# Rescheduling the running |x| maximum search and the second-phase scale setup in the first, attention-only pass on the Vector engine

A Trainium2 kernel in raw Bass, reviewed for correctness before it was run.

## The reference

~~~python
import numpy as np
import jax
import jax.numpy as jnp
def _softmax(x, axis=-1):
    return jax.nn.softmax(x, axis=axis)
def _gelu(x):
    return jax.nn.gelu(x, approximate=True)
def _silu(x):
    return jax.nn.silu(x)
def _sigmoid(x):
    return jax.nn.sigmoid(x)
def _layernorm(x, axis=-1, eps=1e-05):
    m = jnp.mean(x, axis=axis, keepdims=True)
    v = jnp.var(x, axis=axis, keepdims=True)
    return (x - m) / jnp.sqrt(v + eps)
def _scatter_add(tgt, idx, src, axis=0):
    return tgt.at[idx].add(src)
def _segment_sum(src, seg, n):
    return jax.ops.segment_sum(src, seg, n)
kernel_name = 'mk_seq_postln_d1_jaxref_r4_a609ce'
def setup_inputs(seed: int=0):
    np.random.seed(seed)
    _w = jnp.asarray
    def _L0_attn_setup():
        import jax, jax.numpy as jnp
        import numpy as np
        EMB = 512
        HEADS = 16
        HEAD_DIM = EMB // HEADS
        MIN_WINDOW = 64
        MAX_WINDOW = 64
        ROPE_BASE = 10000.0
        def _rotate_half(t):
            x1 = t[..., ::2]
            x2 = t[..., 1::2]
            return jnp.stack((-x2, x1), axis=-1).reshape(t.shape)
        def _rope_tables(seq_len, dtype):
            inv_freq = 1.0 / ROPE_BASE ** (jnp.arange(0, HEAD_DIM, 2, dtype=jnp.float32) / HEAD_DIM)
            pos = jnp.arange(seq_len, dtype=jnp.float32)
            freqs = jnp.outer(pos, inv_freq)
            emb = jnp.concatenate([freqs, freqs], axis=-1)
            return (jnp.cos(emb)[None, None].astype(dtype), jnp.sin(emb)[None, None].astype(dtype))
        def _forward(x, w_qkv, w_out, w_c1, w_c2):
            B, S, _ = x.shape
            scale = HEAD_DIM ** (-0.5)
            qkv = x @ w_qkv.T
            qkv = qkv.reshape(B, S, 3, HEADS, HEAD_DIM).transpose(2, 0, 3, 1, 4)
            q, k, v = (qkv[0], qkv[1], qkv[2])
            cos, sin = _rope_tables(S, x.dtype)
            q = q * cos + _rotate_half(q) * sin
            k = k * cos + _rotate_half(k) * sin
            scores = jnp.einsum('bhqd,bhkd->bhqk', q, k) * scale
            var = jnp.var(x.reshape(B, -1), axis=1, ddof=1)
            var_norm = jax.nn.sigmoid(var * 10.0 - 5.0)
            x_mean = x.mean(axis=1)
            hidden = jax.nn.silu(x_mean @ w_c1.T)
            learned = jax.nn.sigmoid(hidden @ w_c2.T)[:, 0]
            complexity = (var_norm + learned) / 2.0
            window_f = MIN_WINDOW + complexity * (MAX_WINDOW - MIN_WINDOW)
            window = window_f.mean().astype(jnp.int32)
            window = jnp.maximum(jnp.minimum(window, S), MIN_WINDOW)
            pos = jnp.arange(S)
            rel = pos[:, None] - pos[None, :]
            keep = (rel >= 0) & (rel < window)
            scores = jnp.where(keep[None, None], scores, -jnp.inf)
            attn = jax.nn.softmax(scores, axis=-1)
            out = jnp.einsum('bhqk,bhkd->bhqd', attn, v)
            out = out.transpose(0, 2, 1, 3).reshape(B, S, EMB)
            return out @ w_out.T
        key = jax.random.key(seed)
        ks = jax.random.split(key, 5)
        B, S = (2, 512)
        x = jax.random.normal(ks[0], (B, S, EMB), dtype=jnp.float32)
        w_qkv = jax.random.normal(ks[1], (3 * EMB, EMB), dtype=jnp.float32) * EMB ** (-0.5)
        w_out = jax.random.normal(ks[2], (EMB, EMB), dtype=jnp.float32) * EMB ** (-0.5)
        w_c1 = jax.random.normal(ks[3], (EMB // 4, EMB), dtype=jnp.float32) * 0.1 * EMB ** (-0.5)
        w_c2 = jax.random.normal(ks[4], (1, EMB // 4), dtype=jnp.float32) * 0.1 * (EMB // 4) ** (-0.5)
        return {'x': x, 'w_qkv': w_qkv, 'w_out': w_out, 'w_c1': w_c1, 'w_c2': w_c2}
    _L0_attn_in = _L0_attn_setup()
    def _L0_ffn_setup():
        import jax, jax.numpy as jnp
        import numpy as np
        HIDDEN = 512
        INTER = 2048
        B, S = (4, 256)
        def _qmatmul(x, w_int8, scale):
            y = jnp.einsum('bsh,ho->bso', x, w_int8.astype(x.dtype))
            return y * scale
        key = jax.random.key(seed)
        ks = jax.random.split(key, 7)
        x = jax.random.normal(ks[0], (B, S, HIDDEN), dtype=jnp.float32)
        w_gate = jax.random.randint(ks[1], (HIDDEN, INTER), -128, 128, dtype=jnp.int32).astype(jnp.int8)
        w_up = jax.random.randint(ks[2], (HIDDEN, INTER), -128, 128, dtype=jnp.int32).astype(jnp.int8)
        w_down = jax.random.randint(ks[3], (INTER, HIDDEN), -128, 128, dtype=jnp.int32).astype(jnp.int8)
        s_gate = jax.random.uniform(ks[4], (INTER,), dtype=jnp.float32) * 0.02 + 0.001
        s_up = jax.random.uniform(ks[5], (INTER,), dtype=jnp.float32) * 0.02 + 0.001
        s_down = jax.random.uniform(ks[6], (HIDDEN,), dtype=jnp.float32) * 0.02 + 0.001
        return {'x': x, 'w_gate': w_gate, 'w_up': w_up, 'w_down': w_down, 's_gate': s_gate, 's_up': s_up, 's_down': s_down}
    _L0_ffn_in = _L0_ffn_setup()
    _d = {'L0_attn_x': _L0_attn_in['x'], 'L0_attn_w_qkv': _L0_attn_in['w_qkv'], 'L0_attn_w_out': _L0_attn_in['w_out'], 'L0_attn_w_c1': _L0_attn_in['w_c1'], 'L0_attn_w_c2': _L0_attn_in['w_c2'], 'L0_ffn_w_gate': _L0_ffn_in['w_gate'], 'L0_ffn_w_up': _L0_ffn_in['w_up'], 'L0_ffn_w_down': _L0_ffn_in['w_down'], 'L0_ffn_s_gate': _L0_ffn_in['s_gate'], 'L0_ffn_s_up': _L0_ffn_in['s_up'], 'L0_ffn_s_down': _L0_ffn_in['s_down']}
    _x0 = _d['L0_attn_x']
    _d['L0_attn_x'] = jax.random.normal(jax.random.fold_in(jax.random.key(seed), 1), (1, 4096, 512), dtype=_x0.dtype)
    del _x0
    return _d
def reference(L0_attn_x, L0_attn_w_qkv, L0_attn_w_out, L0_attn_w_c1, L0_attn_w_c2, L0_ffn_w_gate, L0_ffn_w_up, L0_ffn_w_down, L0_ffn_s_gate, L0_ffn_s_up, L0_ffn_s_down):
    def _L0_attn_ref(x, w_qkv, w_out, w_c1, w_c2):
        import jax, jax.numpy as jnp
        import numpy as np
        EMB = 512
        HEADS = 16
        HEAD_DIM = EMB // HEADS
        MIN_WINDOW = 64
        MAX_WINDOW = 64
        ROPE_BASE = 10000.0
        def _rotate_half(t):
            x1 = t[..., ::2]
            x2 = t[..., 1::2]
            return jnp.stack((-x2, x1), axis=-1).reshape(t.shape)
        def _rope_tables(seq_len, dtype):
            inv_freq = 1.0 / ROPE_BASE ** (jnp.arange(0, HEAD_DIM, 2, dtype=jnp.float32) / HEAD_DIM)
            pos = jnp.arange(seq_len, dtype=jnp.float32)
            freqs = jnp.outer(pos, inv_freq)
            emb = jnp.concatenate([freqs, freqs], axis=-1)
            return (jnp.cos(emb)[None, None].astype(dtype), jnp.sin(emb)[None, None].astype(dtype))
        def _forward(x, w_qkv, w_out, w_c1, w_c2):
            B, S, _ = x.shape
            scale = HEAD_DIM ** (-0.5)
            qkv = x @ w_qkv.T
            qkv = qkv.reshape(B, S, 3, HEADS, HEAD_DIM).transpose(2, 0, 3, 1, 4)
            q, k, v = (qkv[0], qkv[1], qkv[2])
            cos, sin = _rope_tables(S, x.dtype)
            q = q * cos + _rotate_half(q) * sin
            k = k * cos + _rotate_half(k) * sin
            scores = jnp.einsum('bhqd,bhkd->bhqk', q, k) * scale
            var = jnp.var(x.reshape(B, -1), axis=1, ddof=1)
            var_norm = jax.nn.sigmoid(var * 10.0 - 5.0)
            x_mean = x.mean(axis=1)
            hidden = jax.nn.silu(x_mean @ w_c1.T)
            learned = jax.nn.sigmoid(hidden @ w_c2.T)[:, 0]
            complexity = (var_norm + learned) / 2.0
            window_f = MIN_WINDOW + complexity * (MAX_WINDOW - MIN_WINDOW)
            window = window_f.mean().astype(jnp.int32)
            window = jnp.maximum(jnp.minimum(window, S), MIN_WINDOW)
            pos = jnp.arange(S)
            rel = pos[:, None] - pos[None, :]
            keep = (rel >= 0) & (rel < window)
            scores = jnp.where(keep[None, None], scores, -jnp.inf)
            attn = jax.nn.softmax(scores, axis=-1)
            out = jnp.einsum('bhqk,bhkd->bhqd', attn, v)
            out = out.transpose(0, 2, 1, 3).reshape(B, S, EMB)
            return out @ w_out.T
        return _forward(x, w_qkv, w_out, w_c1, w_c2)
    def _L0_ffn_ref(x, w_gate, w_up, w_down, s_gate, s_up, s_down):
        import jax, jax.numpy as jnp
        import numpy as np
        HIDDEN = 512
        INTER = 2048
        B, S = (4, 256)
        def _qmatmul(x, w_int8, scale):
            y = jnp.einsum('bsh,ho->bso', x, w_int8.astype(x.dtype))
            return y * scale
        gate = jax.nn.silu(_qmatmul(x, w_gate, s_gate))
        up = _qmatmul(x, w_up, s_up)
        fuse = gate * up
        return _qmatmul(fuse, w_down, s_down)
    x = L0_attn_x
    x = _layernorm(x + _L0_attn_ref(x, L0_attn_w_qkv, L0_attn_w_out, L0_attn_w_c1, L0_attn_w_c2), axis=-1)
    x = _layernorm(x + _L0_ffn_ref(x, L0_ffn_w_gate, L0_ffn_w_up, L0_ffn_w_down, L0_ffn_s_gate, L0_ffn_s_up, L0_ffn_s_down), axis=-1)
    return x
_drawn_inputs = setup_inputs
def setup_inputs(seed=0):
    import zlib
    import numpy as np
    out = dict(_drawn_inputs(seed))
    spreads = {}
    factors = {}
    for name, (base, spread) in spreads.items():
        noise = np.random.default_rng([zlib.crc32(name.encode()), seed]).standard_normal(out[name].shape)
        drawn = base * np.exp(spread * noise) if base else spread * noise
        out[name] = jnp.asarray(drawn.astype(out[name].dtype))
    for name, factor in factors.items():
        out[name] = (out[name] * factor).astype(out[name].dtype)
    return out
~~~

## The kernel before

This version passed the check below.

Parts that the change does not touch are left out, as marked.

~~~python
from contextlib import ExitStack
import concourse.bass as bass
from concourse import mybir
F32 = mybir.dt.float32
F16 = mybir.dt.float16
BF16 = mybir.dt.bfloat16
I32 = mybir.dt.int32
ALU = mybir.AluOpType
ACT = mybir.ActivationFunctionType
AX = mybir.AxisListType
P = 128
EMB = 512
HEADS = 16
HEAD_DIM = EMB // HEADS
HALF = HEAD_DIM // 2
WINDOW = 64
INTER = 2048
EPS = 1e-5
SCALE = float(HEAD_DIM) ** -0.5
KC = EMB // P
TILE = 512
NB = TILE // P
HG = 4
NG = HEADS // HG
STEPS = NB * NG
X1_SCALE = 2.0 ** 10
MASKED = -(2.0 ** 120)
EXPONENT_BITS = 0x7F800000
SPLIT_FROM = 2
SEARCHED = (2, 3, 3)
SEARCH_FROM = 10
TURN_AT = 7
assert STEPS == INTER // P and WINDOW * 2 == P
def done(kind, instruction):
    instruction.then_inc(kind[0], 1)
def wait(kind, eng, tile, n):
    sem, per_tile = kind
    value = tile * per_tile + (n + 1)
    if isinstance(value, int) and value <= 0:
        return
    eng.wait_ge(sem, value)
def free_view(ap, dims, offset=0):
    return bass.AP(ap.tensor, ap.offset + offset, [list(ap.ap[0])] + [list(d) for d in dims])
def build(nc, x, xT, w_qkvT, w_outT, w_gate, w_up, w_down, s_gate, s_up, s_down, rope, mask_mid, mask_first,
          eye, out):
    I8 = mybir.dt.int8
    w_gate, w_up, w_down = (w.bitcast(I8) for w in (w_gate, w_up, w_down))
    S = x.shape[0]
    NT = S // TILE
    ctx = ExitStack()
    with ctx:
        def sb(name, shape, dt):
            return ctx.enter_context(nc.sbuf_tensor(name, shape, dt))
        def sem(name):
            return ctx.enter_context(nc.semaphore(name))
        wqkv = sb("wqkv", [P, KC, 3 * EMB], F32)
        wout = sb("wout", [P, KC, EMB], F32)
        wg = sb("wg", [P, KC, INTER], F16)
        wu = sb("wu", [P, KC, INTER], F16)
        wd = sb("wd", [P, STEPS, EMB], F16)
        eye32 = sb("eye32", [P, P], F32)
        eye16 = sb("eye16", [P, P], F16)
        mask_tile = sb("mask_tile", [P, P], BF16)
        mask_start = sb("mask_start", [P, P], BF16)
        sdown = sb("sdown", [P, EMB], F32)
        tanh_scale = sb("tanh_scale", [P, STEPS], F32)
        fuse_scale = sb("fuse_scale", [P, STEPS], F32)
        largest = sb("largest", [P, 4], F32)
        power = sb("power", [P, 4], F32)
        part_max = sb("part_max", [P, 2], F32)
        half_max = sb("half_max", [P, 2 * S // TILE - 1], F32)
        qk_scale = sb("qk_scale", [P, 2, 4], F32)
        carry_scale = sb("carry_scale", [P, 1], F32)
        fuse_inv = sb("fuse_inv", [P, 1], F32)
        wait_taker = sb("wait_taker", [P, 1], F32)
        half_power = sb("half_power", [P, 1], F32)
        xT_sb = sb("xT_sb", [P, 2, KC, P], F32)
        tables = sb("tables", [P, NB, 4, HALF], F32)
        qkT = sb("qkT", [P, 2 * NB + 1, HEADS, P], F16)
        v_own = sb("v_own", [P, NB, EMB], F32)
        v_cross = sb("v_cross", [P, NB + 1, EMB], F32)
        probs = sb("probs", [P, HG, P], F32)
        probsT = sb("probsT", [P, HG, P], F32)
        row_sum = sb("row_sum", [P, 2, HG], F32)
        inv_sum = sb("inv_sum", [P, 2, HG], F32)
        x1 = sb("x1", [P, NB, EMB], F32)
        x1T = sb("x1T", [P, 2, KC, TILE], F16)
        fuse = sb("fuse", [P, STEPS, 2, TILE], F16)
        ffn_tmp = sb("ffn_tmp", [P, 2, TILE], F32)
        y = sb("y", [P, 2, EMB], F32)
        row_max = sb("row_max", [P, 2, HG], F32)
        neg_max = sb("neg_max", [P, 2, HG], F32)
        stats = sb("stats", [P, 2, 6], F32)
        mean_var = sb("mean_var", [P, 2, 4], F32)
        rstd = sb("rstd", [P, 2], F32)
        x_rows = x1T[:, :, :, :].rearrange("p a k t -> p (a k t)").bitcast(F32).rearrange("p (b n) -> p b n", b=NB)
        fuse32 = fuse[:, :, :, :].rearrange("p s a t -> p (s a t)").bitcast(F32)
        ROPE_AT, SPLIT_AT = 8, 12
        rope_t = [fuse32[:, (ROPE_AT + i) * EMB:(ROPE_AT + i + 1) * EMB] for i in range(4)]
        split_at = SPLIT_AT * 2 * TILE
        qk_split = fuse[:, :, :, :].rearrange("p s a t -> p (s a t)")[:, split_at:split_at + 2 * HEADS * P]\
            .rearrange("p (z h r d) -> p z h r d", z=2, h=HEADS, r=4)
        x1_split = qkT[:, 2:4, :, :].rearrange("p s h c -> p (s h c)").rearrange("p (b z n) -> p b z n", b=NB, z=2)
        bank = [ctx.enter_context(nc.psum_tensor(f"bank{i}", [P, 512], F32)) for i in range(8)]
        bank32 = [b[:, :] for b in bank]
        bank16 = [b[:, :].bitcast(F16) for b in bank]
        S_BANK, PT_BANK, T_BANK, O_BANK = 4, 5, 6, 7
        TURN_BANKS = (PT_BANK, T_BANK, O_BANK, PT_BANK)
        def ev(name, per_tile):
            return sem(name), per_tile
        v_done = ev("v_done", NB)
        qk_done = ev("qk_done", NB)
        x1_turned = ev("x1_turned", NB)
        qk_turned = ev("qk_turned", STEPS)
        scores_done = ev("scores_done", STEPS)
        probs_turned = ev("probs_turned", STEPS)
        pv_done = ev("pv_done", STEPS)
        gate_done = ev("gate_done", STEPS)
        up_done = ev("up_done", STEPS)
        down_done = ev("down_done", NB)
        proj_done = ev("proj_done", NB)
        v_kept = ev("v_kept", NB)
        x1T_kept = ev("x1T_kept", NB)
        qk_high = ev("qk_high", 4 * NB)
        fuse_high = ev("fuse_high", STEPS)
        qkT_kept_s = ev("qkT_kept_s", 2 * (NB - 1))
        exp_done = ev("exp_done", 2 * STEPS)
        tanh_done = ev("tanh_done", STEPS)
        probsT_kept = ev("probsT_kept", STEPS)
        x1_high = ev("x1_high", NB)
        o_kept = ev("o_kept", NB)
        k_carried = ev("k_carried", 1)
        tables_scaled = ev("tables_scaled", 1)
        even_read = ev("even_read", 1)
        rope_read = ev("rope_read", NB)
        rope_done = ev("rope_done", NB)
        qk_low = ev("qk_low", NB)
        qkT_kept_v = ev("qkT_kept_v", 2 * (NB - 1) + NG)
        max_done = ev("max_done", STEPS)
        bias_done = ev("bias_done", STEPS)
        gated = ev("gated", STEPS)
        fused = ev("fused", STEPS)
        fuse_low = ev("fuse_low", STEPS)
        sum_inverted = ev("sum_inverted", 2 * STEPS)
        probs_ready = ev("probs_ready", 2 * STEPS)
        down_read = ev("down_read", NB)
        ln2_chain = ev("ln2_chain", 5 * NB)
        y_ready = ev("y_ready", NB)
        proj_read = ev("proj_read", NB)
        ln1_chain = ev("ln1_chain", 4 * NB)
        x1_ready = ev("x1_ready", NB)
        x1_low = ev("x1_low", NB)
        rstd2 = ev("rstd2", NB)
        rstd1 = ev("rstd1", NB)
        xT_in = [sem(f"xT_in{i}") for i in range(2)]
        tables_in = sem("tables_in")
        rows_in = sem("rows_in")
        y_moved = [sem(f"y_moved{i}") for i in range(2)]
        wout_in, wffn_in, const_in, sdown_in = sem("wout_in"), sem("wffn_in"), sem("const_in"), sem("sdown_in")
        wqkv_in = [sem(f"wqkv_in{i}") for i in range(3)]
        setup = sem("setup")
        SETUP_MAXIMA, SETUP_ALL = 5, 24
        pool_setup = sem("pool_setup")
        consts_ready = sem("consts_ready")
        wg32, wu32 = (w[:, :, :].rearrange("p k n -> p (k n)").bitcast(F32) for w in (wg, wu))
        x1_flat = x1[:, :, :].rearrange("p b n -> p (b n)")
        PART = NB * EMB
        stage = [wg32[:, 0:PART], wg32[:, PART:2 * PART], wu32[:, 0:PART], wu32[:, PART:2 * PART],
                 fuse32[:, 0:PART], fuse32[:, PART:2 * PART], x1_flat]
        assert len(stage) == NT - 1 and 2 * PART <= ROPE_AT * EMB
        stage_in = [sem(f"stage_in{i}") for i in range(NT - 1)]
        halves_searched = sem("halves_searched")
        HALVES = 2 * (NT - 1)
        assert sum(SEARCHED) + STEPS - SEARCH_FROM >= HALVES
        raw_const = y[:, :, :].rearrange("p a n -> p (a n)")
        s_raw = ffn_tmp[:, 0, 0:2 * STEPS]
        def tile_rows(a):
            return x[bass.ds(a * TILE, TILE), :].rearrange("(b p) n -> p b n", p=P)
        def wait_qkT(eng, a, j, m):
            if j == NB - 1:
                wait(qkT_kept_v, eng, a, 2 * j + m)
            else:
                wait(qkT_kept_s if m % 2 else qkT_kept_v, eng, a, 2 * j + m // 2)
        def turned_qk(j, m):
            b = T_BANK if j == NB - 1 else TURN_BANKS[m]
            q_slot, k_slot = j, 2 * NB - 1 - j
            dst = free_view(qkT[:, q_slot, HG * m, :], [[(k_slot - q_slot) * HEADS * P, 2], [1, HG * P]])
            return dst, bank16[b].rearrange("p (z c) -> p z c", z=2)
        def probs_place(s, ffn):
            return probs[:, :, :] if ffn or s % 2 == 0 else ffn_tmp[:, 1, :].rearrange("p (h c) -> p h c", h=HG)
        def pt_bank(s, ffn):
            return PT_BANK if ffn or s % 2 == 0 else 1
        def probsT_place(s, ffn):
            return probsT[:, :, :] if ffn or s % 2 == 0 else ffn_tmp[:, 0, :].rearrange("p (h c) -> p h c", h=HG)
        def proj_bank(j, ffn):
            return 2 + j % 2 if ffn or j < 2 else j - 2
        def x1_bank(j, attn):
            return O_BANK if attn else (O_BANK, T_BANK, S_BANK, PT_BANK)[j]
        def score_bank(s, ffn):
            return S_BANK if ffn or s % 2 == 0 else 0
        def bodies(eng, body):
            body(0, True, False)
            with eng.Fori(1, NT) as t:
                body(t, True, True)
            body(NT, False, True)
        block = ctx.enter_context(nc.Block())
        @block.sync
        def _(sp):
            def load_xT(a, j):
                wait(qk_done, sp, a, j - 2)
                src = xT.rearrange("(k p) s -> p k s", p=P)[:, :, bass.ds(a * TILE + j * P, P)]
                sp.dma_start(xT_sb[:, j % 2, :, :], src).then_inc(xT_in[j % 2], 16)
            def load_wqkv(part):
                cols = slice(part * EMB, (part + 1) * EMB)
                sp.dma_start(wqkv[:, :, cols], w_qkvT.rearrange("(k p) n -> p k n", p=P)[:, :, cols])\
                    .then_inc(wqkv_in[part], 16)
            def load_stage(which):
                for i in which:
                    dst = stage[i].rearrange("p (b n) -> p b n", b=NB)
                    sp.dma_start(dst, tile_rows(i + 1)).then_inc(stage_in[i], 16)
            load_wqkv(2)
            def body(t, attn, ffn):
                if not attn:
                    return
                a = t
                load_xT(a, 0)
                if not ffn:
                    for src, dst in ((s_gate, s_raw[:, 0:STEPS]), (s_up, s_raw[:, STEPS:2 * STEPS]),
                                     (mask_first, raw_const[:, 2 * P:3 * P])):
                        sp.dma_start(dst, src).then_inc(const_in, 16)
                    sp.dma_start(x_rows, tile_rows(0)).then_inc(rows_in, 16)
                    load_wqkv(0)
                    load_wqkv(1)
                load_xT(a, 1)
                if ffn:
                    wait(rope_read, sp, a - 1, NB - 1)
                src = rope[bass.ds(a * TILE, TILE), :].rearrange("(b p) c -> p b c", p=P)
                sp.dma_start(tables[:, :, :, :].rearrange("p b c i -> p b (c i)"), src).then_inc(tables_in, 16)
                if not ffn:
                    load_stage(range(0, 3))
                load_xT(a, 2)
                if not ffn:
                    load_stage(range(3, 5))
                load_xT(a, 3)
                if ffn:
                    wait(up_done, sp, t - 1, STEPS - 1)
                    sp.dma_start(x_rows, tile_rows(a)).then_inc(rows_in, 16)
                else:
                    load_stage(range(5, NT - 1))
                    sp.dma_start(wout[:, :, :], w_outT.rearrange("(k p) n -> p k n", p=P)).then_inc(wout_in, 16)
                    sp.dma_start(sdown[:, :], s_down.to_broadcast([P, EMB])).then_inc(sdown_in, 16)
            bodies(sp, body)
        @block.gpsimd
        def _(pool):
            pool.dma_start(raw_const[:, 0:P], eye).then_inc(y_moved[0], 16)
            pool.dma_start(raw_const[:, P:2 * P], mask_mid).then_inc(y_moved[1], 16)
            pool.memset(half_power[:, :], -0.5).then_inc(pool_setup, 1)
            pool.wait_ge(setup, SETUP_MAXIMA)
            pool.partition_all_reduce(power[:, 0:3], largest[:, 0:3], P, bass.bass_isa.ReduceOp.absmax)\
                .then_inc(pool_setup, 1)
            pool.dma_start(wd[:, :, :], w_down.rearrange("(s p) n -> p s n", p=P)).then_inc(wffn_in, 16)
            pool.wait_ge(halves_searched, HALVES + 1)
            pool.partition_all_reduce(power[:, 3:4], largest[:, 3:4], P, bass.bass_isa.ReduceOp.absmax)\
                .then_inc(pool_setup, 1)
            pool.wait_ge(pool_setup, 3)
            pool.dma_start(wg[:, :, :], w_gate.rearrange("(k p) n -> p k n", p=P)).then_inc(wffn_in, 16)
            pool.dma_start(wu[:, :, :], w_up.rearrange("(k p) n -> p k n", p=P)).then_inc(wffn_in, 16)
            def body(t, attn, ffn):
                if ffn:
# ... lines 270 to 288 left out
        def _(pe):
# ... lines 290 to 372 left out
            def body(t, attn, ffn):
                a, f = t, t - 1
                for j in range(NB):
                    if attn:
# ... lines 377 to 379 left out
                        else:
                            wait(v_kept, pe, a, j - 1)
                        if j == 0 and not ffn:
                            pe.wait_ge(wqkv_in[2], 16)
                        done(v_done, qkv(j, 2, bank32[S_BANK]))
# ... lines 385 to 398 left out
                    if attn:
# ... lines 400 to 403 left out
                        for part in range(2):
                            if j == 0 and not ffn:
                                pe.wait_ge(wqkv_in[part], 16)
                            last = qkv(j, part, bank32[2 * (j % 2) + part])
                        done(qk_done, last)
                        if j == 1 and not ffn:
                            pe.wait_ge(consts_ready, 1)
                        if j:
                            for m in range(NG):
                                turn_qk(a, j - 1, m, ffn)
                if attn and not ffn:
                    scores(t, a, 0, ffn)
                    scores(t, a, 1, ffn)
                for s in range(STEPS):
# ... lines 418 to 423 left out
                    if ffn:
                        rows = slice(0, TILE)
                        if s == 0 and not attn:
                            wait(proj_read, pe, a - 1, NB - 1)
                            wait(x1T_kept, pe, f, 1)
# ... lines 429 to 448 left out
                    if attn:
                        turn_probs(a, s, ffn)
                        if s and not ffn:
                            weigh_v(a, s - 1, ffn)
                    if attn and not ffn and 0 <= s - TURN_AT < NG:
                        turn_qk(a, NB - 1, s - TURN_AT, ffn)
                if attn and not ffn:
                    weigh_v(a, STEPS - 1, ffn)
                for j in range(NB):
# ... lines 458 to 472 left out
                    if attn:
                        if j == 0 and not ffn:
                            pe.wait_ge(wout_in, 16)
                        wait(o_kept, pe, a, j)
                        if not ffn:
                            wait(*((rope_read, pe, a, NB - 1) if j < 2 else (exp_done, pe, a, 2 * STEPS - 1) if j == 2
                                   else (probsT_kept, pe, a, STEPS - 1)))
# ... lines 480 to 491 left out
        def _(act):
# ... lines 493 to 518 left out
            def body(t, attn, ffn):
# ... lines 520 to 544 left out
                for s in range(STEPS):
# ... lines 546 to 559 left out
                    if attn and ffn:
                        if s and s % NG == 0:
                            keep_o(a, s // NG - 1)
                        keep_probsT(a, s, ffn)
                    if attn and not ffn:
                        if s:
                            keep_probsT(a, s - 1, ffn)
# ... lines 567 to 572 left out
                if attn:
                    if not ffn:
                        keep_probsT(a, STEPS - 1, ffn)
                    keep_o(a, NB - 1)
# ... lines 577 to 583 left out
        def _(dve):
# ... lines 585 to 602 left out
            def split_low(a, j, parts=range(4)):
# ... lines 604 to 611 left out
                if parts[-1] == 3:
                    done(qk_low, last)
            def search(i):
                dve.wait_ge(stage_in[i // 2], 16)
                half = stage[i // 2][:, i % 2 * PART // 2:(i % 2 + 1) * PART // 2]
                dve.tensor_reduce(half_max[:, i + 1:i + 2], half, AX.X, ALU.max,
                                  apply_absolute_value=True).then_inc(halves_searched, 1)
            def weights(a, s, ffn, half):
                n = 2 * s + half
                two = slice(2 * half, 2 * half + 2)
                wait(exp_done, dve, a, n)
                done(sum_inverted, dve.reciprocal(inv_sum[:, s % 2, two], row_sum[:, s % 2, two]))
                wait(sum_inverted, dve, a, n)
                place = probs_place(s, ffn)[:, two, :]
                done(probs_ready, dve.tensor_tensor(place, place, free_view(inv_sum[:, s % 2, two], [[1, 2], [0, P]]),
                                                     ALU.mult))
            def maxima(a, s, ffn):
                wait(scores_done, dve, a, s)
                dve.memset(wait_taker[:, :], 0.0)
                mask = mask_start if (isinstance(a, int) and a == 0 and s < NG) else mask_tile
                for h in range(HG):
                    unit = bank32[score_bank(s, ffn)][:, h * P:(h + 1) * P]
                    last = dve.tensor_tensor_reduce(out=unit, in0=unit, in1=mask[:, :], scale=1.0, scalar=MASKED,
                                                    op0=ALU.add, op1=ALU.max, accum_out=row_max[:, s % 2, h:h + 1])
                done(max_done, last)
                wait(max_done, dve, a, s)
                done(bias_done, dve.tensor_scalar(neg_max[:, s % 2, :], row_max[:, s % 2, :],
                                                   qk_scale[:, int(ffn), 3:4], None, ALU.mult))
            def swiglu(f, s):
                tmp = ffn_tmp[:, s % 2, :]
                wait(tanh_done, dve, f, s)
                done(gated, dve.scalar_tensor_tensor(out=tmp, in0=tmp, scalar=1.0, in1=bank32[2 * (s % 2)],
                                                      op0=ALU.add, op1=ALU.mult))
                wait(up_done, dve, f, s)
                wait(gated, dve, f, s)
                done(fused, dve.scalar_tensor_tensor(out=tmp, in0=bank32[2 * (s % 2) + 1],
                                                      scalar=fuse_scale[:, s:s + 1], in1=tmp,
                                                      op0=ALU.mult, op1=ALU.mult))
            def add_x(a, j, ffn):
                wait(proj_done, dve, a, j)
                done(proj_read, dve.tensor_tensor(x1[:, j, :], bank32[proj_bank(j, ffn)], x_rows[:, j, :], ALU.add))
            def moments(chain, tile, first, rows, z):
                st, mv = stats[:, z, :], mean_var[:, z, :]
                done(chain, dve.bn_stats(st, rows))
                wait(chain, dve, tile, first)
                dve.tensor_tensor(mv[:, 0:2], st[:, 1:3], st[:, 4:6], ALU.add)
                done(chain, dve.tensor_tensor(mv[:, 2:3], st[:, 1:2], st[:, 4:5], ALU.subtract))
                wait(chain, dve, tile, first + 1)
                dve.tensor_scalar(mv[:, 0:1], mv[:, 0:1], 0.5, None, ALU.mult)
                dve.scalar_tensor_tensor(out=mv[:, 3:4], in0=mv[:, 2:3], scalar=0.25, in1=mv[:, 2:3],
                                         op0=ALU.mult, op1=ALU.mult)
                done(chain, dve.tensor_scalar(mv[:, 1:2], mv[:, 1:2], 1.0 / EMB, EPS, ALU.mult, ALU.add))
                wait(chain, dve, tile, first + 2)
                done(chain, dve.tensor_tensor(mv[:, 1:2], mv[:, 1:2], mv[:, 3:4], ALU.add))
            def body(t, attn, ffn):
                a, f = t, t - 1
                if attn:
                    before = qkT[:, 2 * NB, :, WINDOW:P]
                    if ffn:
                        wait_qkT(dve, a - 1, NB - 1, NG - 1)
                        dve.wait_ge(setup, SETUP_ALL)
                        done(k_carried, dve.tensor_copy(before, qkT[:, NB, :, WINDOW:P]))
                    else:
                        done(k_carried, dve.memset(before, 0.0))
                    dve.wait_ge(tables_in, (a + 1) * 16)
                    flat = tables[:, :, :, :].rearrange("p b c i -> p (b c i)")
                    done(tables_scaled, dve.tensor_scalar(flat, flat, qk_scale[:, int(ffn), 1:2], None, ALU.mult))
                    wait(tables_scaled, dve, a, 0)
                    for j in range(NB):
                        if j:
                            keep_qkT(a, j - 1, 0)
                            keep_qkT(a, j - 1, 2)
                        if j < NB - 1:
                            rope_products(a, j)
                            rope_sums(a, j)
                            split_low(a, j)
                            if not ffn:
                                for i in range(sum(SEARCHED[:j]), sum(SEARCHED[:j + 1])):
                                    search(i)
                for s in range(STEPS):
                    if attn and (ffn or s == 0):
                        maxima(a, s, ffn)
                    if attn and not ffn and s + 1 < STEPS:
                        maxima(a, s + 1, ffn)
                    if ffn and s:
                        swiglu(f, s - 1)
                    if attn:
                        if s == 0:
                            rope_products(a, NB - 1, (0, 3))
                        weights(a, s, ffn, 0)
                        weights(a, s, ffn, 1)
                        if s == 0:
                            rope_products(a, NB - 1, (1, 2))
                        if s == 1:
                            rope_sums(a, NB - 1)
                        if 0 <= s - SPLIT_FROM < 4:
                            split_low(a, NB - 1, [s - SPLIT_FROM])
                        if 0 <= s - TURN_AT - int(not ffn) < NG:
                            keep_qkT(a, NB - 1, s - TURN_AT - int(not ffn))
                        if not ffn and 0 <= s - SEARCH_FROM < HALVES - sum(SEARCHED):
                            search(sum(SEARCHED) + s - SEARCH_FROM)
                if attn and not ffn:
                    dve.wait_ge(halves_searched, HALVES)
                    dve.tensor_reduce(largest[:, 3:4], half_max[:, :], AX.X, ALU.max).then_inc(halves_searched, 1)
                    setup_others()
                if ffn:
                    swiglu(f, STEPS - 1)
                for j in range(NB):
                    rows_y, rows_x1 = y[:, j % 2, :], x1[:, j, :]
                    if ffn:
                        wait(down_done, dve, f, j)
                        dve.wait_ge(y_moved[j % 2], (f * (NB // 2) + (j // 2 + 1)) * 16)
                        done(down_read, dve.tensor_tensor(rows_y, bank32[j % 2], sdown[:, :], ALU.mult))
                        wait(down_read, dve, f, j)
                        done(ln2_chain, dve.tensor_tensor(rows_y, rows_y, rows_x1, ALU.add))
                        wait(ln2_chain, dve, f, 5 * j)
                        moments(ln2_chain, f, 5 * j + 1, rows_y, 1)
                    if attn:
                        if j == 0:
                            dve.wait_ge(rows_in, (a + 1) * 16)
                        if ffn:
                            add_x(a, j, ffn)
                        else:
                            for ahead in ((0, 1), (2,), (3,), ())[j]:
                                add_x(a, ahead, ffn)
                        wait(proj_read, dve, a, j)
                        moments(ln1_chain, a, 4 * j, rows_x1, 0)
                    if ffn:
                        wait(rstd2, dve, f, j)
                        done(y_ready, dve.tensor_scalar(rows_y, rows_y, mean_var[:, 1, 0:1], rstd[:, 1:2],
                                                         ALU.subtract, ALU.mult))
                    if attn:
                        wait(rstd1, dve, a, j)
                        done(x1_ready, dve.tensor_scalar(rows_x1, rows_x1, mean_var[:, 0, 0:1], rstd[:, 0:1],
                                                          ALU.subtract, ALU.mult))
                        wait(x1_high, dve, a, j)
                        done(x1_low, dve.scalar_tensor_tensor(out=x1_split[:, j, 1, :], in0=rows_x1, scalar=X1_SCALE,
                                                               in1=x1_split[:, j, 0, :], op0=ALU.mult,
                                                               op1=ALU.subtract))
            count = [4]
            def chained(instruction):
                count[0] += 1
                instruction.then_inc(setup, 1)
                dve.wait_ge(setup, count[0])
            def to_powers(big):
                chained(dve.tensor_scalar(big, big, 1e-12, None, ALU.max))
                chained(dve.tensor_scalar(big.bitcast(I32), big.bitcast(I32), EXPONENT_BITS, None, ALU.bitwise_and))
            def scores_scales(z):
                place = [qk_scale[:, z, i:i + 1] for i in range(4)]
                chained(dve.tensor_tensor(place[0], power[:, 3 * z:3 * z + 1], power[:, 1:2], ALU.mult))
                chained(dve.tensor_scalar(place[0], place[0], 0.125, None, ALU.mult))
                chained(dve.reciprocal(place[1], place[0]))
                chained(dve.tensor_scalar(place[2], place[0], place[0], SCALE, ALU.mult, ALU.mult))
                chained(dve.tensor_scalar(place[3], place[2], -1.0, None, ALU.mult))
            def setup_others():
                dve.wait_ge(pool_setup, 3)
                to_powers(power[:, 3:4])
                scores_scales(1)
                chained(dve.tensor_scalar(carry_scale[:, :], qk_scale[:, 0, 0:1], qk_scale[:, 1, 1:2], None, ALU.mult))
                wait_qkT(dve, 0, NB - 1, NG - 1)
                wait(pv_done, dve, 0, STEPS - 1)
                last_k = qkT[:, NB, :, WINDOW:P]
                chained(dve.tensor_scalar(last_k, last_k, carry_scale[:, :], None, ALU.mult))
                chained(dve.reciprocal(fuse_inv[:, :], power[:, 2:3]))
                chained(dve.tensor_scalar(fuse_scale[:, :], fuse_scale[:, :], fuse_inv[:, :],
                                          0.5 * 2.0 ** -18 / X1_SCALE ** 2, ALU.mult, ALU.mult))
                dve.wait_ge(sdown_in, 16)
                chained(dve.tensor_scalar(sdown[:, :], sdown[:, :], power[:, 2:3], 2.0 ** 18, ALU.mult, ALU.mult))
                assert count[0] == SETUP_ALL
            dve.memset(v_cross[WINDOW:P, 0, :], 0.0)
            dve.wait_ge(const_in, 3 * 16)
            for i in range(2):
                dve.wait_ge(y_moved[i], 16)
            dve.tensor_copy(eye32[:, :], raw_const[:, 0:P])
            dve.tensor_copy(eye16[:, :], raw_const[:, 0:P])
            dve.tensor_copy(mask_tile[:, :], raw_const[:, P:2 * P])
            dve.tensor_copy(mask_start[:, :], raw_const[:, 2 * P:3 * P])
            dve.tensor_scalar(tanh_scale[:, :], s_raw[:, 0:STEPS], 0.5 / X1_SCALE, None, ALU.mult)
            dve.tensor_tensor(fuse_scale[:, :], s_raw[:, 0:STEPS], s_raw[:, STEPS:2 * STEPS], ALU.mult)\
                .then_inc(consts_ready, 1)
            dve.wait_ge(consts_ready, 1)
            dve.tensor_reduce(largest[:, 2:3], fuse_scale[:, :], AX.X, ALU.max,
                              apply_absolute_value=True).then_inc(setup, 1)
            dve.wait_ge(rows_in, 16)
            dve.tensor_reduce(half_max[:, 0:1], x_rows, AX.XY, ALU.max, apply_absolute_value=True).then_inc(setup, 1)
            for part in range(2):
                dve.wait_ge(wqkv_in[part], 16)
                dve.tensor_reduce(part_max[:, part:part + 1], wqkv[:, :, part * EMB:(part + 1) * EMB], AX.XY, ALU.max,
                                  apply_absolute_value=True).then_inc(setup, 1)
            dve.wait_ge(setup, 4)
            dve.tensor_copy(largest[:, 0:1], half_max[:, 0:1])
            chained(dve.tensor_tensor(largest[:, 1:2], part_max[:, 0:1], part_max[:, 1:2], ALU.max))
            dve.wait_ge(pool_setup, 2)
            to_powers(power[:, 0:3])
            scores_scales(0)
            bodies(dve, body)
_OUT = (1, 4096, 512)
def kernel(L0_attn_x, L0_attn_w_qkv, L0_attn_w_out, L0_attn_w_c1, L0_attn_w_c2, L0_ffn_w_gate, L0_ffn_w_up,
           L0_ffn_w_down, L0_ffn_s_gate, L0_ffn_s_up, L0_ffn_s_down):
    import numpy as np
    import concourse.bacc as bacc
    from concourse.bass_utils import run_bass_kernel_spmd
    x = np.asarray(L0_attn_x)[0]
    n_rows = x.shape[0]
    w = np.asarray(L0_attn_w_qkv)
    q, k, v = w[0:EMB], w[EMB:2 * EMB], w[2 * EMB:3 * EMB]
    w_qkvT = np.ascontiguousarray(np.concatenate([q[0::2], k[0::2], q[1::2], k[1::2], v], axis=0).T)
    inv_freq = np.float32(1.0) / np.power(np.float32(10000.0),
                                          np.arange(0, HEAD_DIM, 2, dtype=np.float32) / np.float32(HEAD_DIM))
    freqs = np.outer(np.arange(n_rows, dtype=np.float32), inv_freq.astype(np.float32))
    cos, sin = np.cos(freqs), np.sin(freqs)
    even = np.arange(0, HEAD_DIM, 2) % HALF
    odd = np.arange(1, HEAD_DIM, 2) % HALF
    rope = np.concatenate([cos[:, even], sin[:, even], cos[:, odd], sin[:, odd]], axis=1).astype(np.float32)
    row, key = np.arange(WINDOW)[:, None], np.arange(WINDOW)[None, :]
    own = np.where(key <= row, 0.0, MASKED)
    earlier = np.where(key > row, 0.0, MASKED)
    nothing = np.full((WINDOW, WINDOW), MASKED)
    mask_mid = np.block([[own, earlier], [earlier, own]]).astype(np.float32)
    mask_first = np.block([[own, nothing], [earlier, own]]).astype(np.float32)
    arrays = {
        "x": x,
        "xT": np.ascontiguousarray(x.T),
        "w_qkvT": w_qkvT,
        "w_outT": np.ascontiguousarray(np.asarray(L0_attn_w_out).T),
        "w_gate": np.ascontiguousarray(L0_ffn_w_gate).view(np.int32),
        "w_up": np.ascontiguousarray(L0_ffn_w_up).view(np.int32),
        "w_down": np.ascontiguousarray(L0_ffn_w_down).view(np.int32),
        "s_gate": np.ascontiguousarray(np.asarray(L0_ffn_s_gate).reshape(STEPS, P).T),
        "s_up": np.ascontiguousarray(np.asarray(L0_ffn_s_up).reshape(STEPS, P).T),
        "s_down": np.ascontiguousarray(np.asarray(L0_ffn_s_down).reshape(1, EMB)),
        "rope": rope,
        "mask_mid": mask_mid,
        "mask_first": mask_first,
        "eye": np.eye(P, dtype=np.float32),
    }
    nc = bacc.Bacc("TRN2", target_bir_lowering=False, num_devices=1)
    args = [nc.dram_tensor(n, a.shape, mybir.dt.from_np(a.dtype), kind="ExternalInput").ap()
            for n, a in arrays.items()]
    out = nc.dram_tensor("out", (n_rows, EMB), F32, kind="ExternalOutput").ap()
# ... lines 852 to 855 left out
~~~

## The change

The Vector engine finds the largest |x| over tiles 1 to 7 in fourteen half-tile reductions, and from it derives the scales used from the second pass on. The change takes four of these reductions out of the busy attention steps. Two stay in steps 14 and 15, two run after the steps, and the last two with the final reduce run beside the first residual add. The remaining scale setup moves to the end of the pass, so the cross-partition reduce on GpSimd and the weight loads behind it overlap with the first layer norm.

~~~diff
--- before.py
+++ after.py
@@ -27,9 +27,9 @@
 MASKED = -(2.0 ** 120)
 EXPONENT_BITS = 0x7F800000
 SPLIT_FROM = 2
 SEARCHED = (2, 3, 3)
-SEARCH_FROM = 10
+SEARCH_FROM = 14
 TURN_AT = 7
 assert STEPS == INTER // P and WINDOW * 2 == P
 def done(kind, instruction):
     instruction.then_inc(kind[0], 1)
@@ -170,9 +170,10 @@
         assert len(stage) == NT - 1 and 2 * PART <= ROPE_AT * EMB
         stage_in = [sem(f"stage_in{i}") for i in range(NT - 1)]
         halves_searched = sem("halves_searched")
         HALVES = 2 * (NT - 1)
-        assert sum(SEARCHED) + STEPS - SEARCH_FROM >= HALVES
+        AT_END = sum(SEARCHED) + STEPS - SEARCH_FROM
+        assert AT_END < HALVES - 2
         raw_const = y[:, :, :].rearrange("p a n -> p (a n)")
         s_raw = ffn_tmp[:, 0, 0:2 * STEPS]
         def tile_rows(a):
             return x[bass.ds(a * TILE, TILE), :].rearrange("(b p) n -> p b n", p=P)
@@ -707,14 +708,13 @@
                         if 0 <= s - SPLIT_FROM < 4:
                             split_low(a, NB - 1, [s - SPLIT_FROM])
                         if 0 <= s - TURN_AT - int(not ffn) < NG:
                             keep_qkT(a, NB - 1, s - TURN_AT - int(not ffn))
-                        if not ffn and 0 <= s - SEARCH_FROM < HALVES - sum(SEARCHED):
+                        if not ffn and s >= SEARCH_FROM:
                             search(sum(SEARCHED) + s - SEARCH_FROM)
                 if attn and not ffn:
-                    dve.wait_ge(halves_searched, HALVES)
-                    dve.tensor_reduce(largest[:, 3:4], half_max[:, :], AX.X, ALU.max).then_inc(halves_searched, 1)
-                    setup_others()
+                    for i in range(AT_END, HALVES - 2):
+                        search(i)
                 if ffn:
                     swiglu(f, STEPS - 1)
                 for j in range(NB):
                     rows_y, rows_x1 = y[:, j % 2, :], x1[:, j, :]
@@ -733,8 +733,14 @@
                             add_x(a, j, ffn)
                         else:
                             for ahead in ((0, 1), (2,), (3,), ())[j]:
                                 add_x(a, ahead, ffn)
+                                if ahead == 0:
+                                    search(HALVES - 2)
+                                    search(HALVES - 1)
+                                    dve.wait_ge(halves_searched, HALVES)
+                                    dve.tensor_reduce(largest[:, 3:4], half_max[:, :], AX.X, ALU.max)\
+                                        .then_inc(halves_searched, 1)
                         wait(proj_read, dve, a, j)
                         moments(ln1_chain, a, 4 * j, rows_x1, 0)
                     if ffn:
                         wait(rstd2, dve, f, j)
@@ -747,8 +753,10 @@
                         wait(x1_high, dve, a, j)
                         done(x1_low, dve.scalar_tensor_tensor(out=x1_split[:, j, 1, :], in0=rows_x1, scalar=X1_SCALE,
                                                                in1=x1_split[:, j, 0, :], op0=ALU.mult,
                                                                op1=ALU.subtract))
+                if attn and not ffn:
+                    setup_others()
             count = [4]
             def chained(instruction):
                 count[0] += 1
                 instruction.then_inc(setup, 1)
~~~

## The check

The check is the build for the chip, then a run in the instruction-level simulator with its race detector on. The run must end, and the outputs must be finite and agree with the reference within bounds. The ways it can end:

A. it passes
B. a data race: two accesses to the same memory (SBUF, PSUM or DRAM) that nothing orders, a PSUM bank conflict among them
C. a semaphore race: a wait that different increments can meet, or an increment or clear that is not ordered with a wait and can change what the wait sees
D. deadlock or hang: instructions wait on each other for ever, whether the build finds the cycle, the simulator stops, or the run times out
E. NaN or inf turns up in an output or on the way
F. wrong values: finite, but they differ from the reference by more than the check allows
G. a read of memory that was never written or still holds another tile's data, or an access out of bounds
H. the build refuses the kernel: no space, an operand or instruction that the hardware rules do not allow, or a check of the builder such as low-precision accumulation
I. the chip stops the program with an error

## The review, before the run

**Counts.** `S` = 4096, so `NT` = 8, there are 7 stages and `HALVES` = 14. `SEARCHED` covers halves 0–7. Steps 14 and 15 do halves 8 and 9. `AT_END` = 8 + 16 − 14 = 10, so `range(10, 12)` does halves 10 and 11. The last two are 12 and 13. Each half is searched once, and both assertions hold. `halves_searched` reaches 14, then 15 with the final reduce, which meets GpSimd's `HALVES + 1`. Only Vector increments it, in order.

**The buffer behind halves 12 and 13.** `search(i)` reads `stage[i // 2]`, so both read `stage[6]`, which is `x1_flat`. Half 12 covers `x1[:, 0:2, :]` and half 13 covers `x1[:, 2:4, :]`. The two searches now run inside `for ahead in ((0, 1), ...)`, after `add_x(a, ahead, ffn)` has run with `ahead == 0`. That `add_x` writes `x1[:, 0, :]`. Two orderings are in question:

- **DMA write against Vector write.** The stage load of tile 7 fills all of `x1` and signals `stage_in[6]`. The only wait on that semaphore is in `search(12)` and `search(13)`. In the old order both ran before any `add_x`. Now `add_x(a, 0)` waits only for `rows_in` and `proj_done`. `proj_done` leads back through the Tensor engine to `wout_in`, a later DMA from the same issuer. The Trainium skill's DMA page says that issue order on one queue does not order completion. Unless `wout_in` covers that load too: The two writes of `x1[:, 0, :]` are unordered.
- **Vector write against Vector read.** `add_x(a, 0)` writes `x1[:, 0, :]` and increments `proj_read`. `search(12)` then reads those bytes after waiting only for `stage_in[6]`. The first `wait(proj_read, dve, a, j)` comes after the whole `ahead` loop. The skill's VectorE page states that the drain between Vector instructions does not make a same-engine read-after-write safe. The rest of the kernel agrees: every such pair has a wait, for example `wait(down_read, dve, f, j)` and `wait(sum_inverted, dve, a, n)`.

**Values if neither race were caught.** Tile 7's first 128 rows drop out of the maximum, and tile 0's `x + attn` rows enter it. `to_powers` keeps only the exponent. The maximum of about two million normals lies near 5, and the remaining rows should still give a value in [4, 8). The scale would probably be the same, so a plain output comparison may not see the fault.

**Checked and found safe.**
- `add_x(a, 1)` after the search reads: `dve.wait_ge(halves_searched, HALVES)` stands between them.
- `half_max` has 15 columns. Column 0 is finished before `wait_ge(setup, 4)`, the others before the final reduce.
- Stages 0–3 lie in `wg` and `wu`. GpSimd loads the real weights only after `halves_searched` 15 and `pool_setup` 3.
- Stages 4 and 5 fill `fuse32[:, 0:4096]`, below `ROPE_AT * EMB` = 4096. The rope and split scratch starts above that.
- `setup_others` at the end still does 12 chained steps (12 to 24). Its carried-key scaling touches `qkT` slot 4, while `x1_split` uses slots 2 and 3.
- The next pass's Vector code waits for `SETUP_ALL` before using `qk_scale[:, 1]`. The scaled `fuse_scale` and `sdown` are first used there.
- Progress: `add_x(a, 0)` needs the first-pass projection, and no visible first-pass line waits for GpSimd's late weight loads. No cycle is visible.
- No new operand shape, dtype or allocation appears, so the build has nothing new to refuse.

**Least trust.** The place is the pair of searches under `if ahead == 0`, on `x1`. The race detector should report the unordered `x1[:, 0, :]` accesses, against the DMA or against the search.

A 6%, B 87%, C 2%, D 1%, E 0.5%, F 2%, G 1%, H 0.3%, I 0.2%

Forecast: B.

## The result

The version failed with a data race.

~~~text
RaceCondition: Single-core race (core 0)
READ(x1) without proper synchronization with prior op WRITE(x1) which is DVE instruction #309, but this READ is only synchronized with DVE instructions through #305.
Prior Instruction I-3943 : DVE TensorTensor wait:S[proj_done]>=1 out=[dt.float32@x1_set:[[2048, 128], [1, 512]]] in=[dt.float32@bank2_set:[[512, 128], [1, 512]], dt.float32@x1T_set:[[2048, 128], [1, 512]]] op=AluOpType.add  update:S[proj_read]++1
Current Instruction I-3945 : DVE TensorReduce wait:S[stage_in6]>=16 out=[dt.float32@half_max_set+13:[[15, 128], [1, 1]]] in=[dt.float32@x1_set:[[2048, 128], [1, 1024]]] op=AluOpType.max axis=AxisListType.X apply_absolute_value=True  update:S[halves_searched]++1
~~~

## The repair

A later version passed the same check. Against the failing version:

~~~diff
--- before.py
+++ after.py
@@ -159,20 +159,20 @@
         wout_in, wffn_in, const_in, sdown_in = sem("wout_in"), sem("wffn_in"), sem("const_in"), sem("sdown_in")
         wqkv_in = [sem(f"wqkv_in{i}") for i in range(3)]
         setup = sem("setup")
         SETUP_MAXIMA, SETUP_ALL = 5, 24
         pool_setup = sem("pool_setup")
         consts_ready = sem("consts_ready")
         wg32, wu32 = (w[:, :, :].rearrange("p k n -> p (k n)").bitcast(F32) for w in (wg, wu))
         x1_flat = x1[:, :, :].rearrange("p b n -> p (b n)")
         PART = NB * EMB
-        stage = [wg32[:, 0:PART], wg32[:, PART:2 * PART], wu32[:, 0:PART], wu32[:, PART:2 * PART],
-                 fuse32[:, 0:PART], fuse32[:, PART:2 * PART], x1_flat]
+        stage = [x1_flat, wg32[:, 0:PART], wg32[:, PART:2 * PART], wu32[:, 0:PART], wu32[:, PART:2 * PART],
+                 fuse32[:, 0:PART], fuse32[:, PART:2 * PART]]
         assert len(stage) == NT - 1 and 2 * PART <= ROPE_AT * EMB
         stage_in = [sem(f"stage_in{i}") for i in range(NT - 1)]
         halves_searched = sem("halves_searched")
         HALVES = 2 * (NT - 1)
         AT_END = sum(SEARCHED) + STEPS - SEARCH_FROM
         assert AT_END < HALVES - 2
         raw_const = y[:, :, :].rearrange("p a n -> p (a n)")
         s_raw = ffn_tmp[:, 0, 0:2 * STEPS]
         def tile_rows(a):
~~~

## Why

**The fault.** In the first pass, trip `t` = 0, the changed loop runs `add_x(a, 0, ffn)` and then, under `if ahead == 0`, `search(HALVES - 2)` and `search(HALVES - 1)`. With `HALVES` = 14 these are halves 12 and 13. Both read `stage[6]`, which in the failing version is `x1_flat`. `add_x(a, 0)` writes `x1[:, 0, :]`, the first 512 columns of that buffer. Half 12 reads the first 1024.

The message fits this pair. I-3943 is the residual add: it waits for `proj_done`, reads `bank2` (`proj_bank(0, False)` is 2) and increments `proj_read`. I-3945 writes `half_max_set+13`, and `search(i)` writes column `i + 1`, so `i` = 12. Its only wait is `S[stage_in6]>=16`, a DMA semaphore, which says nothing about the add. The first `wait(proj_read, dve, a, j)` stands after the whole `ahead` loop.

The numbers can be counted too, if waits take no number of their own. Backwards from the add at #309, #308 and #307 are `search(11)` and `search(10)`, and #306 is `search(9)` of step 15. Then #305 is the last `probs_ready` product of step 15. The add's own `proj_done` wait would reach back to that product through the other engines. That chain lies partly in left-out lines, so this reading is an inference that fits "through #305".

**More than a missing wait.** The add destroys data that the search needs. Half 12 should read raw rows of tile 7, yet it comes after tile 0's `x + attn` has overwritten the first 128 of them. A `wait(proj_read, dve, a, 0)` before the search should answer this message, but would leave the maximum taken over the wrong rows (not run).

**The repair.** Its one change is the order of `stage`: `x1_flat` moves from index 6 to index 0. Halves 0 and 1 now read `x1`, and `SEARCHED[0]` = 2 places them after block `j` = 0 of the rotary work, long before any `add_x`. Later Vector waits, such as `wait(sum_inverted, dve, a, n)` on a later Vector instruction, then cover those reads before `x1` is written. `search(0)` also waits for `stage_in[0]`, so the DMA into `x1` has landed first.

Halves 12 and 13 now read `fuse32[:, PART:2 * PART]`, columns 2048 to 4095. The residual add does not write there, and the scratch space starts at 8 × 512 = 4096. This cures the fault: both the order and the searched data are right. The search positions, `AT_END` and the late `setup_others()` stay as they were and the version passed, so none of them is a fault by itself: the place of the last two searches failed because their buffer was `x1`.

**Not settled.** The DMA load of tile 7 into `x1` and the residual add, which comes earlier in code order than the reported read, drew no report. The tool named only the later pair, which suggests that it counts the DMA as ordered. No run shows whether the failing version's output would have stayed within bounds.

## On a chip

Yes by the code: the add comes before the search in Vector order, so the maximum can miss the first 128 rows of tile 7 and take in tile 0's sums instead, though `to_powers` keeps only the exponent and would probably hide it. The Trainium skill's VectorE page also says that the drain does not make a same-engine read-after-write safe, so the search could see a mix of old and new values. Nothing shown measures this case.

## The review in hindsight

The review forecast B and named the pair that the tool reported. The deciding step was to resolve `stage[i // 2]` for the two searches that were moved last: "`search(i)` reads `stage[i // 2]`, so both read `stage[6]`, which is `x1_flat`." From there it saw that `add_x(a, 0)` writes the same bytes, that `search(12)` waits only for `stage_in[6]`, and that the first wait on `proj_read` comes after the loop.

It also saw that the moved search reads the wrong rows, and why a comparison of outputs might not notice.

One point the run speaks against: "The two writes of `x1[:, 0, :]` are unordered." That pair, the DMA and the residual add, comes first in code order, and the tool did not report it. Much of the Tensor engine's code is left out. The review covered itself by allowing either pair in its last paragraph.

## What to carry to other kernels

When a read is moved later in a kernel, resolve the buffer it reads through every alias and index table, and list each write to that buffer that the move steps over. Two instructions on the same Vector engine still need a wait for a read-after-write. If the stepped-over write replaces the data that the read wanted, adding a wait mends only the order; move the read back or give it another buffer, as the repair did by reordering the staging list.
